# A change to a kernel

A Trainium2 kernel in raw Bass. Each change is traced through the code before it is run; then its result is given, and at the end why.

## The inputs

The reference program's inputs, by name, type and shape:

~~~text
x: float32 [8, 512, 256]
ctx_1024: float32 [8, 512, 256]
L0_attn_w_qkv: float32 [256, 768]
L0_attn_w_proj: float32 [256, 256]
L0_xattn_Wq: float32 [256, 256]
L0_xattn_bq: float32 [256]
L0_xattn_Wk: float32 [256, 256]
L0_xattn_bk: float32 [256]
L0_xattn_Wv: float32 [256, 256]
L0_xattn_bv: float32 [256]
L0_xattn_Wo: float32 [256, 256]
L0_xattn_bo: float32 [256]
L0_ffn_wqkv: float32 [2, 256, 1536]
L0_ffn_q_scale: float32 [2, 64]
L0_ffn_k_scale: float32 [2, 64]
L0_ffn_wo: float32 [2, 512, 256]
L0_ffn_ln_g: float32 [2, 256]
L0_ffn_ln_b: float32 [2, 256]
L0_ffn_w1: float32 [2, 256, 1364]
L0_ffn_b1: float32 [2, 1364]
L0_ffn_w2: float32 [2, 682, 256]
L0_ffn_b2: float32 [2, 256]
~~~

## The kernel

This version passes the check below. Parts that the changes do not touch are left out, as marked.

~~~python
from contextlib import ExitStack
import numpy as np
import concourse.bass as bass
from concourse import mybir
F32 = mybir.dt.float32
F32R = mybir.dt.float32r
BF16 = mybir.dt.bfloat16
ALU = mybir.AluOpType
ACT = mybir.ActivationFunctionType
AX = mybir.AxisListType.X
P = 128
S = 512
# ... lines 13 to 55 left out
FIRST_BATCH = (
    ("tr", 0), ("tr_hi", 0), ("tr", 1), ("tr_hi", 1), ("tr_lo", 0), ("tr_lo", 1), ("rope", 0, 0), ("rope_out", 0, 0), ("mix", 0, 0),
    ("rope", 0, 1), ("rope_out", 0, 1), ("mix", 0, 1), ("rope", 1, 0), ("rope_out", 1, 0), ("mix_sum", 0, 0), ("heads_hi", 0, 0), ("mix_sum", 0, 1),
    ("rope", 1, 1), ("rope_out", 1, 1), ("heads_hi", 0, 1), ("heads_lo", 0, 0), ("heads_lo", 0, 1),
# ... lines 60 to 62 left out
LAST_STEP = (
# ... lines 64 to 68 left out
    (35, "proj", (NV - 3, 0)), (35, "res", (NV - 3, 0)), (35, "stats", (NV - 3, 0)), (35, "rstd", (NV - 3, 0)), (35, "norm", (NV - 3, 0)),
    (37, "proj", (NV - 3, 1)), (37, "res", (NV - 3, 1)), (37, "stats", (NV - 3, 1)), (37, "rstd", (NV - 3, 1)), (37, "norm", (NV - 3, 1)),
    (39, "scale", (NV - 2, 0)), (39, "scale", (NV - 2, 1)), (46, "add_bo", (NV - 1,)),
    (48, "wtr", (0, 0, 0)), (48, "wtr", (0, 0, 1)), (48, "wzero", (0, 0)),
    (49, "wtrh", (0, 0, 0)), (49, "wtrh", (0, 0, 1)), (49, "wtrl", (0, 0, 0)), (49, "wtrl", (0, 0, 1)),
    (50, "out_hi", (NV - 2, 0)), (50, "out_lo", (NV - 2, 0)), (52, "out_hi", (NV - 2, 1)), (52, "out_lo", (NV - 2, 1)),
    (54, "wqk", (0, 0, 0)), (54, "wqk", (0, 0, 1)),
    (54, "proj", (NV - 2, 0)), (54, "res", (NV - 2, 0)), (54, "stats", (NV - 2, 0)), (54, "rstd", (NV - 2, 0)), (54, "norm", (NV - 2, 0)),
    (55, "proj", (NV - 2, 1)), (55, "res", (NV - 2, 1)), (55, "stats", (NV - 2, 1)), (55, "rstd", (NV - 2, 1)), (55, "norm", (NV - 2, 1)),
# ... lines 78 to 81 left out
LAST_BATCH = (
    (-3.146, "inv", ()), (-1.407, "inv_out", ()), (2.196, "spread", ()), (-0.509, "scale", (0,)), (-0.692, "out_hi", (0,)), (-0.177, "scale", (1,)),
    (0.068, "out_lo", (0,)), (-0.011, "out_hi", (1,)), (0.444, "out_lo", (1,)), (0.354, "res", (0,)), (0.923, "stats", (0,)), (1.38, "res", (1,)),
    (1.507, "stats", (1,)), (0.264, "proj", (0,)), (1.375, "rstd", (0,)), (1.431, "proj", (1,)), (2.256, "rstd", (1,)), (1.633, "norm_last", (0,)),
# ... lines 86 to 94 left out
def head_stages():
    out = []
    orders = [(range(0, NB), SELF_ORDER), (range(NB, NV), CROSS_ORDER)]
    lags = [k for _, order in orders for _, _, _, k in order]
# ... lines 99 to 101 left out
    last = {(kind,) + part for _, kind, part in LAST_STEP} | {(kind, NV - 1) + part for _, kind, part in LAST_BATCH} | set(LAST_HEADS)
    places = {}
    def put(step, place, stage):
        places.setdefault(96 * step + place, []).append(stage)
    for step in range(min(lags), NV + max(lags)):
        for batches, order in orders:
            for place, kind, part, k in order:
# ... lines 109 to 112 left out
                if vb == NB - 1 and (kind, part) == ("rope", (1, 1)):
# ... lines 114 to 116 left out
                if vb == NB - 1 and (kind, part) == ("val", (1,)):
# ... lines 118 to 124 left out
        if step == 3:
            put(step, 62, ("fold",))
    for slot, kind, part in LAST_STEP:
        put(NV - 1, 3 * slot + 2, (kind,) + part)
    for n in range(16 * min(lags), 16 * NV + LAG + 1):
        for half in range(2):
            slot = 2 * n + half
            for i in range(2):
                a, b = n, n - LAG
                both = [("score", b // 16, b // 4 % 4, b % 4, half, i), ("amax", a // 16, 4 * (a // 4 % 4) + 2 * i + 1 - half, a % 4)]
                out += [s for s in (both if half == 0 else both[::-1]) if 0 <= s[1] < NV]
                out += places.pop(3 * slot + i, ())
            if half and 0 <= n - LAG - 1 < 16 * NV:
                p = n - LAG - 1
                out.append(("pv", p // 16, p // 4 % 4, p % 4))
# ... lines 140 to 143 left out
WINDOW_ORDER = (
    ("wmax", 0, 0), ("wmax", 1, 0), ("wexp", 3, 1), ("wtr", 0, 0), ("wqn", 1, -1), ("wqkt", 0, -1), ("wtrh", 1, 0), ("wtr", 1, 0), ("wqkt", 1, -1),
    ("wqkl", 1, -1), ("wqkl", 0, -1), ("wqkh", 1, -1), ("wscale", 1, 1), ("wadd", 0, -2), ("wqkh", 0, -1), ("wtrh", 0, 0), ("wrecip", 1, 1),
    ("wpv", 0, 2), ("wv", None, 0), ("wscale", 2, 1), ("wpv", 1, 2), ("chore_lo", None, 1), ("wtrl", 0, 0), ("wtrl", 1, 0), ("woh", None, 2),
    ("wscore", 1, 0), ("wqk", 0, -3), ("wscale", 3, 1), ("wsum", 1, -2), ("wpt", 0, 1), ("wexp", 0, 0), ("wexp", 1, 0), ("wptc", (0, 1), 1),
    ("wqk", 1, -3), ("wvo", 0, -1), ("wol", None, 2), ("wpt", 1, 1), ("wmax", 2, 0), ("wptc", (0, 0), 1), ("wadd", 1, -2), ("chore", None, -3),
    ("wsq", 0, -3), ("wmax", 3, 0), ("wrecip", 0, 0), ("wvo", 1, -1), ("wsum", 0, -3), ("wrot", 0, -3), ("wscale", 0, 0), ("wrot", 1, -3),
    ("wsq", 1, -3), ("wptc", (1, 0), 1), ("wscore", 0, -1), ("wres", None, 2), ("wptc", (1, 1), 1), ("wexp", 2, 0), ("wrn", None, -2),
)
def window_turn(kind, part, L, u):
    if kind == "wvo":
# ... lines 155 to 157 left out
        if part == 0 and 0 <= u < NU:
            return [("wval", L, u)]
# ... lines 160 to 167 left out
def window_stages(L, chores):
# ... lines 169 to 174 left out
    first = min(k for _, _, k in WINDOW_ORDER)
    last = max(k + (BEHIND if kind == "wvo" else 0) for kind, _, k in WINDOW_ORDER)
    for n in range(first + L, NU + last):
        for place, (kind, part, k) in enumerate(WINDOW_ORDER):
            u = n - k
            while seam and seam[0][0] <= n + (place + 0.5) / len(WINDOW_ORDER):
                out.append(seam.pop(0)[1])
            if kind in ("wtr", "wtrh", "wtrl"):
                if n >= 0 and n % 4 == 0 and n // 4 + 1 < NB:
                    out.append((kind, L, n // 4 + 1, part))
            elif kind == "chore":
                if chores:
                    held.append(chores.pop(0))
                    out += held[-1][0]
            elif kind == "chore_lo":
# ... lines 190 to 193 left out
    out += [stage for _, stage in seam]
# ... lines 195 to 199 left out
FIRST_WINDOW = {("wqk", 0, 0, 0), ("wqk", 0, 0, 1)}
def window_first(L):
    if L == 0:
        return [("wzero", 0, 1)]
    return [("wzero", L, k) for k in range(2)] + [(kind, L, 0, half) for kind in ("wtr", "wtrh", "wtrl") for half in range(2)]
def window_fill(L):
    first = min(k for _, _, k in WINDOW_ORDER)
    return [s for kind, part, k in WINDOW_ORDER if k == first and kind not in ("wtr", "wtrh", "wtrl") for s in window_turn(kind, part, L, 0)]
# ... lines 208 to 215 left out
def mlp_stages(L, chores):
    out = [("mout", L, 2), ("mshift", L, 2)]
    for n in range(NB + 2):
        if n == NB:
            out += [("mpart", L, NB - 1, i) for i in range(4)]
        for slot, kind, part, k in MLP_ORDER:
            b = n - k
            if b < 0 or b >= NB:
                continue
            if L == 0 and kind in ("fstat", "frstd", "fnorm", "fstore", "yload", "mres"):
                continue
            if not (kind == "mup" and b == 0 and part[0] < 5 or kind in ("mnorm", "mtr") and b == 1):
                out.append((kind, L, b) + part)
            if L == 0 and kind == "mtail" and b == NB - 1:
                out += window_first(1) + window_fill(1)
# ... lines 231 to 236 stand in the diff
    out += [("load_rot", 1), ("rot", 1)]
    out += mlp_stages(0, [[("load_qkv", 1, 2 * k), ("load_qkv", 1, 2 * k + 1)] for k in range(5)] + [[("split_qkv", 1, k)] for k in range(10)])
    out += [("load_mlp", 1)]
    out += window_stages(1, 3 * [([], [])] + [([("split_mlp", 1, k)], [("split_mlp_lo", 1, k)]) for k in range(14)])
    out += mlp_stages(1, [])
    return out
CROSSED = ("rope", "bias1", "val", "proj", "tr",)
WHOLE = {"rope": 4, "tr": 2}
BANKS = (
    "01245670124567012456701567204156720417204516720451672045617204526417051407514027514620754126075406715240657412067541026754176451"
    "76405176240516742051602156021756024175620147562107456120745612704561270465217046714067145067125460175246014267051420617542601745"
    "26017621076214076251407261540724570245760245176025471602574610275461027564102756412057641267142671042675012476051247152640715246"
# ... lines 249 to 264 left out
def bank_turns(stages):
    turns, n, fills = {}, [0] * 8, [0] * 8
    banks = iter(BANKS)
    def use(key, bank, counted=1):
        n[bank] += 1
        fills[bank] += counted
        turns[key] = (bank, n[bank], fills[bank])
    for s in stages:
        kind, a = s[0], s[1:]
        if s in (("proj", NV - 1, 0), ("proj", NV - 1, 1)):
            use(s, 3)
        elif kind in CROSSED and not (kind in WHOLE and a[0] == 0):
            for k in range(2 if a[-1] == 0 else 0):
                use(s[:-1] + (k,), int(next(banks)))
        elif kind == "maxtr" and len(a) == 3:
            if a[2] == 0:
# ... lines 281 to 286 stand in the diff
        elif kind == "wqk":
            for part in range(2 if a[2] == 0 else 0):
                use(("wqk",) + a[:2] + (part,), part)
        elif kind == "wqkt":
            for part in range(2 if a[2] == 0 else 0):
                use(("wqkt",) + a[:2] + (part,), part)
        elif kind == "wvo":
            if a[2] == 0:
                use(("wval",) + a[:2], 2)
                use(("wout", a[0], a[1] - BEHIND), 3)
        elif kind == "wval":
            use(s, 2)
        elif kind == "wscore":
            for h in range(2):
                use(s + (h,), 4 + h)
        elif kind == "wpt":
            for r in range(2):
                use(s + (r,), 6 + r)
        elif kind == "wpv" and a[2] == 1:
            use(("wo", a[0], a[1]), 3, 0)
        elif kind == "wout":
            use(s, 3)
        elif kind == "mtr":
            use(s, (6 if a[1] else 4) + a[2])
        elif kind == "mup":
            if a[2] < 5:
                use(("gate",) + a, (1, 3 if a[1] else 5)[a[2] % 2])
            use(s, 2 * (a[2] % 2))
        elif kind == "mpart":
            use(("mdown",) + a, 4 + a[2])
        elif kind == "mdown" and a[1] < NB - 1:
            use(s, 4 + a[2] % 2)
    return turns
def last_maxima(vb, half):
    last = {TURNS["amax", vb, h, q][0]: (h, q) for g in range(2 * half, 2 * half + 2) for q in range(4) for h in (4 * g + 1, 4 * g + 3, 4 * g, 4 * g + 2)}
    return last.values()
def places(stages):
    n = {}
    out = {}
# ... lines 326 to 332 stand in the diff
    [f"filled{k}" for k in range(8)] + [f"drained{k}" for k in range(8)] +
    ["ident", "minus_half", "ones_v", "ones", "clear_first", "clear_second", "u_tail", "tab", "bq", "bvo"] +
    [f"x_in{b}" for b in range(NB)] + [f"w_in{k}" for k in range(8)] + [f"x2_out{b}" for b in range(NB)] +
    ["w_hi", "w_lo", "x_hi", "ctx_in", "ctx_lo", "turned", "rope_sum", "heads_hi", "heads_lo", "max_parts", "negmax_in", "pv",
     "ot", "ot_out0", "ot_out1", "oc_in", "sums_in", "recip_rows", "recip_out", "recip_in", "oc_scaled", "oc_hi", "oc_lo", "stats", "mean_var", "var_eps", "rstd", "normed", "normed_last", "x_bo"] +
    [f"rows{s}{t}" for s in range(2) for t in range(2)] +
    [f"crossed_{k}" for k in ("rope", "bias1", "val", "proj", "tr", "wtr", "wqk", "wqkt", "wvo")] +
    ["mask_in", "qks_in", "rot_in", "rot", "cols_in", "u_ones", "xt_zero", "xt_hi"] +
    [f"qkv_in{k}" for k in range(5)] + [f"mlp_in{k}" for k in range(7)] + ["qkv_hi", "qkv_lo", "mlp_hi", "mlp_lo"] +
    ["sq", "q_sumsq", "k_sumsq", "sumsq_max", "rnorm", "q_roped", "k_roped", "k_normed", "qkt_hi", "masked", "expd", "wpv", "recip", "p_scaled", "p_scaled_act", "o_hi"] +
    ["xd_zero", "xs_in0", "xs_in1", "mstats", "mmean", "mvar", "mrstd", "hn", "ht_hi", "ht_lo", "gate5", "u_hi", "u_lo", "y_in", "x_res",
     "fstats", "fmean", "fvar", "frstd", "fnormed", "out"]
)
def build(nc, t):
    with ExitStack() as ctx:
        sem = {n: ctx.enter_context(nc.semaphore("s_" + n)) for n in SEMS}
        PS = ctx.enter_context(nc.psum_tensor("PS", [P, 8, 512], F32))
        X = ctx.enter_context(nc.sbuf_tensor("X", [P, NB, 4, D], F32))
        ident = ctx.enter_context(nc.sbuf_tensor("ident", [P, P], F32))
        mhalf = ctx.enter_context(nc.sbuf_tensor("mhalf", [P, 16], F32))
        def aliases(*tensors):
            with ExitStack() as c:
                return [c.enter_context(nc.sbuf_tensor(*a)) for a in tensors]
# ... lines 356 to 429 left out
        def filled(*stage):
            bank, _, n = TURNS[stage]
            return sem[f"filled{bank}"], n
        def drained(*stage):
            bank, n, _ = TURNS[stage]
            return sem[f"drained{bank}"], n
        def vacant(e, *stage):
            bank, n, _ = TURNS[stage]
# ... lines 438 to 440 left out
        def fills(*stage):
            return sem[f"filled{TURNS[stage][0]}"]
        def drains(*stage):
            return sem[f"drained{TURNS[stage][0]}"]
# ... lines 445 to 489 left out
        def tensor(pe):
            def tr(vb, half):
                if vb < NB:
                    if vb == 0:
                        pe.wait_ge(sem["ident"], 16)
# ... lines 495 to 497 left out
                if vb == 0:
                    bank = vacant(pe, "tr", vb, half)
                    for i in range(4):
                        m = pe.transpose(PS[:, bank, i * P:(i + 1) * P], X[:, vb, i, half * P:(half + 1) * P], ident[:])
                    m.then_inc(fills("tr", vb, half), 1)
# ... lines 503 to 508 left out
                for i in range(4):
                    for r, rows in enumerate(HALVES):
                        k = half ^ r
                        m = pe.transpose(PS[:, TURNS["tr", vb, k][0], i * P + 64 * r:i * P + 64 * r + 64], X[rows, vb % NB, i, k * P:(k + 1) * P], ident[rows, rows])
                        if i == 3:
                            m.then_inc(fills("tr", vb, k) if half else sem["crossed_tr"], 1)
# ... lines 515 to 521 left out
            def project_rows(kind, vb, qk, step):
                if step:
                    crossed(kind, vb, qk, 1)
                for kc in range(2):
                    for n, (a, b) in enumerate(((0, 0), (0, 1), (1, 0))):
                        for r, rows in enumerate(HALVES):
# ... lines 528 to 530 left out
                            if last:
                                m.then_inc(fills(kind, vb, qk, tile) if step else sem["crossed_" + kind], 1)
            def weights_ready(kind, j):
                pe.wait_ge(sem["w_lo"], n_weight(kind, j, 1))
            def rope(vb, qk, tile):
                pe.wait_ge(*drained("tr", vb, 0))
                pe.wait_ge(*drained("tr", vb, 1))
                weights_ready(0, qk)
                if vb == 0:
                    bank = vacant(pe, "rope", vb, qk, tile)
                    project(vb, qk, tile, qk, bank).then_inc(fills("rope", vb, qk, tile), 1)
# ... lines 542 to 545 left out
                project_rows("rope", vb, qk, tile)
            def bias1(vb, qk, tile):
                if qk:
                    pe.wait_ge(sem["ctx_lo"], 2 * (vb - NB) + 2)
                else:
                    pe.wait_ge(*drained("tr", vb, 0))
                    pe.wait_ge(*drained("tr", vb, 1))
# ... lines 553 to 556 left out
                project_rows("bias1", vb, qk, tile)
            def val(vb, step):
# ... lines 559 to 564 left out
                for i in range(2):
                    for kc in range(2):
                        for n, (a, b) in enumerate(((0, 0), (0, 1), (1, 0))):
                            for r, rows in enumerate(HALVES):
# ... lines 569 to 572 left out
                                if last:
                                    m.then_inc(fills("val", vb, half) if step else sem["crossed_val"], 1)
            def fold():
# ... lines 576 to 581 left out
                m.then_inc(fills("fold"), 1)
            def amax(vb, h, qt):
# ... lines 584 to 586 left out
                pe.matmul(PS[:, bank, :], QS[rows, s, h // 2, qt * P:(qt + 1) * P], KS[rows, s, h // 2, :],
                          start=True, stop=True).then_inc(fills("amax", vb, h, qt), 1)
            def maxtr(vb, half):
                pe.wait_ge(sem["max_parts"], 2 * (2 * vb + half + 1))
                bank = vacant(pe, "maxtr", vb, half)
                pe.transpose(PS[0:64, bank, 0:P], f(MB[:, half]).rearrange("p r a n q -> p (r a n q)"), ident[:]).then_inc(fills("maxtr", vb, half), 1)
            def score(vb, g, kt, half, i):
# ... lines 594 to 597 left out
                pe.matmul(PS[:, bank, :], KS[rows, s, pair, kt * P:(kt + 1) * P], QS[rows, s, pair, :],
                          start=True, stop=True).then_inc(fills("score", vb, g, kt, half, i), 1)
            def pv(vb, g, kt):
                if g == 0 and kt == 0:
# ... lines 602 to 604 left out
                    pe.wait_ge(*drained("val", vb, 0))
                    pe.wait_ge(*drained("val", vb, 1))
                for half in range(2):
                    for i in range(2):
                        pe.wait_ge(*drained("score", vb, g, kt, half, i))
# ... lines 610 to 614 left out
                m.then_inc(sem["pv"], 1)
            def project_out_rows(vb, step):
# ... lines 617 to 622 left out
                for i in range(2):
                    for kc in range(2):
                        for n, (a, b) in enumerate(((0, 0), (0, 1), (1, 0))):
                            for r, rows in enumerate(HALVES):
# ... lines 627 to 630 left out
                                if last:
                                    m.then_inc(fills("proj", vb, half) if step else sem["crossed_proj"], 1)
            def proj(vb, half):
# ... lines 634 to 639 left out
                bank = vacant(pe, "proj", vb, half)
# ... lines 641 to 645 left out
                m.then_inc(fills("proj", vb, half), 1)
            def wtr(L, b, half):
                if L:
                    pe.wait_ge(*drained("mdown", 0, b, 3))
                elif b < NB - 1:
# ... lines 651 to 653 left out
                if half == 0:
                    for k in range(2):
                        vacant(pe, "wtr", L, b, k)
                else:
                    crossed("wtr", L, b, 1)
                for i in range(4):
                    for r, rows in enumerate(HALVES):
                        k = half ^ r
                        m = pe.transpose(PS[:, TURNS["wtr", L, b, k][0], i * P + 64 * r:i * P + 64 * r + 64], X[rows, b, i, k * P:(k + 1) * P], ident[rows, rows])
                        if i == 3:
                            m.then_inc(fills("wtr", L, b, k) if half else sem["crossed_wtr"], 1)
            def turned(L, b):
                pe.wait_ge(*drained("wtr", L, b, 0))
                pe.wait_ge(*drained("wtr", L, b, 1))
            def wqk(L, u, step):
                b, i = divmod(u, 4)
                if step:
                    crossed("wqk", L, u, 1)
                else:
# ... lines 673 to 677 left out
                    for part in range(2):
                        vacant(pe, "wqk", L, u, part)
                for kc in range(2):
                    for n, (x, w) in enumerate(((0, 0), (0, 1), (1, 0))):
                        for r, rows in enumerate(HALVES):
# ... lines 683 to 685 left out
                            if last:
                                m.then_inc(fills("wqk", L, u, part) if step else sem["crossed_wqk"], 1)
            def wval(L, u):
# ... lines 689 to 691 left out
                vacant(pe, "wval", L, u)
# ... lines 693 to 695 left out
                m.then_inc(fills("wval", L, u), 1)
            def wvo(L, u, step):
                b, i = divmod(u, 4)
                o = u - BEHIND
                if step:
                    crossed("wvo", L, u, 1)
                else:
                    if o == 0:
                        pe.wait_ge(sem["qkv_lo"], 10 * L + 10)
                    vacant(pe, "wval", L, u)
# ... lines 706 to 710 left out
                for k in range(12):
                    for r, rows in enumerate(HALVES):
                        if step == r:
# ... lines 714 to 716 left out
                            done = fills("wval", L, u)
                        else:
                            c, x, w = outputs[k]
                            m = pe.matmul(PS[:, 3, 0:D], OTr[rows, x, c], WOF[rows, c, w], start=step == k == 0, stop=step == 1 and k == 11)
                            done = fills("wout", L, o)
                        if k == 11:
                            m.then_inc(done if step else sem["crossed_wvo"], 1)
            def wqkt(L, u, step):
                if step:
                    crossed("wqkt", L, u, 1)
                else:
                    pe.wait_ge(sem["q_roped"], tile(L, u))
                    pe.wait_ge(sem["k_normed"], tile(L, u))
                    for part in range(2):
                        vacant(pe, "wqkt", L, u, part)
                for c in range(4):
                    for r, rows in enumerate(HALVES):
                        part = step ^ r
                        m = pe.transpose(PS[:, part, c * P + 64 * r:c * P + 64 * r + 64], RA[rows, u % 2, part, c * P:(c + 1) * P], ident[rows, rows])
                        if c == 3:
                            m.then_inc(fills("wqkt", L, u, part) if step else sem["crossed_wqkt"], 1)
            def wscore(L, u, g):
                i = u % 4
                k0 = 0 if i else P
                if g == 0:
                    pe.wait_ge(*drained("wqkt", L, u, 0))
                    pe.wait_ge(*drained("wqkt", L, u, 1))
                for h in range(2):
                    vacant(pe, "wscore", L, u, g, h)
                keys = slice((i - 1) * P if i else 0, (i + 1) * P)
                for m in range(2):
                    hp = 2 * g + m
                    for n, (q, k) in enumerate(((0, 0), (0, 1), (1, 0))):
                        for h, rows in enumerate(HALVES):
                            last = pe.matmul(PS[:, 4 + h, 256 * m + k0:256 * m + 256], QN[rows, u % 2, q, hp], kT[rows, hp, k, keys], start=n == 0, stop=n == 2)
                            if m == 1 and n == 2:
                                last.then_inc(fills("wscore", L, u, g, h), 1)
            def wpt(L, u, g):
# ... lines 755 to 757 left out
                for r in range(2):
                    vacant(pe, "wpt", L, u, g, r)
                for hh in range(4):
                    for j in js:
                        for r, rows in enumerate(HALVES):
                            at = 64 * (2 * hh + j)
                            m = pe.transpose(PS[:, 6 + r, at:at + 64], PB[rows, u % 2, 4 * g + hh, j * P:(j + 1) * P], ident[rows, rows])
                            if hh == 3 and j == 1:
                                m.then_inc(fills("wpt", L, u, g, r), 1)
            def wpv(L, u, g):
                i = u % 4
                js = (0, 1) if i else (1,)
                pe.wait_ge(*drained("wval", L, u))
                if g == 0:
                    vacant(pe, "wo", L, u)
                for r in range(2):
                    pe.wait_ge(*drained("wpt", L, u, g, r))
# ... lines 775 to 780 left out
                m.then_inc(sem["wpv"], 1)
            def wout(L, u):
# ... lines 783 to 788 left out
                m.then_inc(fills("wout", L, u), 1)
            def mtr(L, b, half):
                pe.wait_ge(sem["hn"], 2 * (NB * L + b) + half + 1)
                bank = vacant(pe, "mtr", L, b, half)
                for i in range(4):
                    m = pe.transpose(PS[:, bank, i * P:(i + 1) * P], HN[:, b % 2, i, half * P:(half + 1) * P], ident[:])
                m.then_inc(fills("mtr", L, b, half), 1)
            def up_group(L, b, w, bank):
                for kc in range(2):
                    m = terms(PS[:, bank, :], [W1[:, kc, k, w * P:(w + 1) * P] for k in range(2)],
                              [HT[:, b % 2, kc, k] for k in range(2)], pe, kc == 0, kc == 1)
                return m
            def mup(L, b, c):
                if c == 0:
                    if b == 0:
                        pe.wait_ge(sem["mlp_lo"], 14 * L + 14)
                    pe.wait_ge(sem["ht_lo"], 2 * (NB * L + b) + 2)
                if c < 5:
                    bank = vacant(pe, "gate", L, b, c)
# ... lines 808 to 813 stand in the diff
                bank = vacant(pe, "mdown", L, b, i)
                for c in range(5):
                    terms(PS[:, bank, 0:D], [UR[b % 2][:, c, k, i * P:(i + 1) * P] for k in range(2)],
                          [W2[:, c, k] for k in range(2)], pe, c == 0, False)
            def mdown(L, b, i):
                if b < NB - 1:
                    mpart(L, b, i)
                if i == 0:
                    pe.wait_ge(sem["u_tail"], NB * L + b + 1)
# ... lines 823 to 829 stand in the diff
                    does[s[0]](*s[1:])
        def scalar(act):
            def split_w(kind, j):
                for kc in range(2):
                    raw, hi, _ = weight_source(kind, j, kc)
                    act.wait_ge(sem[f"w_in{2 * j + kc}"], 16 * (kind + 1))
                    act.copy(hi, raw).then_inc(sem["w_hi"], 1)
            def tr_hi(vb, half):
                act.wait_ge(*filled("tr", vb, half))
                if vb and half == 0:
                    act.wait_ge(*filled("val", vb - 1, 0))
                    act.wait_ge(*filled("val", vb - 1, 1))
                act.copy(xT[:, half, 0], PS[:, TURNS["tr", vb, half][0], :]).then_inc(sem["x_hi"], 1)
            def ctx_hi(vb, kc):
                act.wait_ge(sem["ctx_in"], 16 * (vb - NB + 1))
                for tile in range(2):
                    act.wait_ge(*filled("bias1", vb, 0, tile))
                act.copy(xT[:, kc, 0], tab[:, kc]).then_inc(sem["x_hi"], 1)
            def rope_out(vb, qk, tile):
                act.wait_ge(*filled("rope", vb, qk, tile))
                if vb:
                    act.wait_ge(sem["heads_lo"], n_split(vb - 1, qk, tile))
                act.activation(TM[:, qk, 2 * tile], PS[:, TURNS["rope", vb, qk, tile][0], :], ACT.Copy, scale=1.0 if qk else 0.25).then_inc(
                    drains("rope", vb, qk, tile), 1)
            def bias1_out(vb, qk, tile):
                if vb == NB:
                    act.wait_ge(sem["bq"], 16)
                act.wait_ge(*filled("bias1", vb, qk, tile))
                act.wait_ge(sem["heads_lo"], n_split(vb - 1, qk, tile))
                act.activation(TM[:, qk, tile], PS[:, TURNS["bias1", vb, qk, tile][0], :], ACT.Identity,
                               bias=bq[:, 2 * qk + tile:2 * qk + tile + 1]).then_inc(drains("bias1", vb, qk, tile), 1)
            def heads_hi(vb, qk, tile):
# ... lines 862 to 864 left out
                else:
                    act.wait_ge(*drained("bias1", vb, qk, tile))
# ... lines 867 to 869 left out
            def val_out(vb, half):
                if vb == 0:
                    act.wait_ge(sem["ones_v"], 1)
                if vb >= 2 and half == 0:
                    act.wait_ge(sem["pv"], 16 * (vb - 1))
                act.wait_ge(*filled("val", vb, half))
                src = PS[:, TURNS["val", vb, half][0], :].rearrange("p (t h d) -> p t h d", t=2, d=16)
                for i in range(2):
                    m = act.copy(VP[:, vb % 2, 2 * half + i, :, 0:16], src[:, i])
                m.then_inc(drains("val", vb, half), 1)
            def negmax(vb, half):
                act.wait_ge(*filled("maxtr", vb, half))
                if vb or half:
                    act.wait_ge(sem["negmax_in"], 16 * (2 * vb + half))
                act.activation(NM[0:64], PS[0:64, TURNS["maxtr", vb, half][0], 0:P], ACT.Copy, scale=-1.0).then_inc(drains("maxtr", vb, half), 1)
            def score(vb, g, kt, half, i):
                act.wait_ge(*filled("score", vb, g, kt, half, i))
                n = 16 * vb + 4 * g + kt
                if n >= 2 and half == 0 and i == 0:
                    act.wait_ge(sem["pv"], n - 1)
                act.activation(PT[:, kt % 2, 2 * i + half], PS[:, TURNS["score", vb, g, kt, half, i][0], :], ACT.Exp).then_inc(
                    drains("score", vb, g, kt, half, i), 1)
            def ot(vb, g):
                act.wait_ge(sem["pv"], 16 * vb + 4 * g + 4)
# ... lines 894 to 899 left out
            def split_qkv(L, k):
                if L:
                    hi, _, raw, _ = qkv_source(k)
                    act.wait_ge(sem[f"qkv_in{k // 2}"], 32 * (L + 1))
                    act.copy(hi, raw).then_inc(sem["qkv_hi"], 1)
            def split_mlp(L, k):
                hi, _, raw, _ = mlp_source(k)
                act.wait_ge(sem[f"mlp_in{k // 2}"], 32 * (L + 1))
                act.copy(hi, raw).then_inc(sem["mlp_hi"], 1)
            def wtrh(L, b, half):
                act.wait_ge(*filled("wtr", L, b, half))
                if b >= 2:
                    act.wait_ge(*filled("wval", L, 4 * (b - 2) + 3))
                elif L:
                    act.wait_ge(*filled("mtr", 0, NB - 1, 1))
                act.copy(XT[:, b % 2, half, 0, half:half + S], PS[:, TURNS["wtr", L, b, half][0], :]).then_inc(sem["xt_hi"], 1)
            def wsq(L, u, part):
                act.wait_ge(*filled("wqk", L, u, part))
                if part:
                    act.wait_ge(sem["q_sumsq"], tile(L, u))
                elif tile(L, u) > 1:
                    act.wait_ge(sem["k_sumsq"], tile(L, u) - 1)
                act.activation(SQ[:], PS[:, part, :], ACT.Square).then_inc(sem["sq"], 1)
            def wv(L, u):
                act.wait_ge(*filled("wval", L, u))
                if u >= 3:
                    act.wait_ge(sem["wpv"], nth("wpv", L, u - 3, 1))
                act.copy(V[:, u % 4], PS[:, 2, :]).then_inc(drains("wval", L, u), 1)
            def wqkh(L, u, part):
                act.wait_ge(*filled("wqkt", L, u, part))
                src = PS[:, part, :].rearrange("p (c t) -> p c t", t=P)
                if u >= 2 + part:
                    for h in range(2):
                        act.wait_ge(*filled("wscore", L, u - 2 - part, 1, h))
                act.copy(natural(u, part)[0], src).then_inc(sem["qkt_hi"], 1)
            def wexp(L, u, hp):
                k0 = 0 if u % 4 else P
                if hp % 2:
                    act.wait_ge(*drained("wscore", L, u, hp // 2, 1))
# ... lines 939 to 946 left out
            def wptc(L, u, g, r):
                src = PS[:, 6 + r, :].rearrange("p (m b q) -> p m b q", m=2, b=4)
                dst = PTB[:, 2 * g:2 * g + 2, :, 64 * r:64 * r + 64]
                act.wait_ge(*filled("wpt", L, u, g, r))
                if u:
                    act.wait_ge(sem["wpv"], nth("wpv", L, u - 1, g))
                if u % 4:
                    act.copy(dst, src).then_inc(drains("wpt", L, u, g, r), 1)
                else:
                    for m in range(2):
                        c = act.copy(dst[:, m, 1:4:2], src[:, m, 1:4:2])
                    c.then_inc(drains("wpt", L, u, g, r), 1)
# ... lines 959 to 966 left out
            def woh(L, u):
                act.wait_ge(sem["wpv"], nth("wpv", L, u, 1))
# ... lines 969 to 971 left out
            def mtr(L, b, half):
                bank, n = TURNS["mtr", L, b, half][0], 2 * (NB * L + b) + half
# ... lines 974 to 984 left out
            def mup(L, b, c):
                q, n = c % 2, P if c < 5 else 62
                if c < 5:
                    act.wait_ge(*filled("gate", L, b, c))
                    gate, bias, done = PS[:, TURNS["gate", L, b, c][0], :], cols[:, L, 5 + c:6 + c], drains("gate", L, b, c)
# ... lines 990 to 994 left out
                elif b:
# ... lines 996 to 1008 left out
            does = dict(wscale=wscale, split_w=split_w, tr_hi=tr_hi, ctx_hi=ctx_hi, rope_out=rope_out, bias1_out=bias1_out, heads_hi=heads_hi, val_out=val_out,
# ... lines 1010 to 1014 left out
        def vector(dve):
# ... lines 1016 to 1026 left out
            def tr_lo(vb, half):
                bank = TURNS["tr", vb, half][0]
                dve.wait_ge(sem["x_hi"], n_xhi(vb, half))
                dve.tensor_tensor(xT[:, half, 1], PS[:, bank, :], f(xT[:, half, 0]), ALU.subtract).then_inc(drains("tr", vb, half), 1)
            def mix(vb, qk, tile):
                if vb == 0:
# ... lines 1033 to 1035 left out
                    dve.wait_ge(*drained("rope", vb, qk, tile))
# ... lines 1037 to 1052 left out
            def amax(vb, h, qt):
                dve.wait_ge(*filled("amax", vb, h, qt))
                c = 4 * (h % 2) + h % 8 // 2
                dve.tensor_reduce(MX[:, vb % 2, h // 8, qt, c:c + 1], PS[:, TURNS["amax", vb, h, qt][0], :], AX, ALU.max).then_inc(
                    drains("amax", vb, h, qt), 1)
            def fold():
                dve.wait_ge(*filled("fold"))
                dve.tensor_tensor(bb[:, 1], PS[:, TURNS["fold",][0], 0:D], bb[:, 1], ALU.add).then_inc(drains("fold"), 1)
# ... lines 1061 to 1065 left out
            def res(vb, half):
                b = vb % NB
                xx = X[:, b, 2 * half:2 * half + 2]
                dve.wait_ge(*filled("proj", vb, half))
                if vb >= NB:
                    dve.wait_ge(sem["x_bo"], vb - NB + 1)
                dve.tensor_tensor(xx, PS[:, TURNS["proj", vb, half][0], :].rearrange("p (t d) -> p t d", t=2), xx, ALU.add).then_inc(
                    drains("proj", vb, half), 1)
            def stats(vb, half):
                n, T = 2 * vb + half, LNT[:, half]
                dve.wait_ge(*drained("proj", vb, half))
# ... lines 1077 to 1097 left out
            def split_qkv(L, k):
                if L == 0:
                    hi, lo, raw, _ = qkv_source(k)
# ... lines 1101 to 1104 left out
            def wzero(L, k):
                if L:
                    dve.wait_ge(*filled("mtr", 0, NB - 1, 1))
                elif k:
                    dve.wait_ge(sem["pv"], 16 * NV)
# ... lines 1110 to 1112 left out
            def wtrl(L, b, half):
                dve.wait_ge(sem["xt_hi"], nth("wtrh", L, b, half))
                hi, lo = (XT[:, b % 2, half, k, half:half + S] for k in range(2))
                dve.tensor_tensor(lo, PS[:, TURNS["wtr", L, b, half][0], :], f(hi), ALU.subtract).then_inc(drains("wtr", L, b, half), 1)
            def wrot(L, u, part):
# ... lines 1118 to 1123 left out
                if u >= 2:
                    dve.wait_ge(*filled("wqkt", L, u - 2, part))
# ... lines 1126 to 1132 left out
                m.then_inc(drains("wqk", L, u, part), 1)
# ... lines 1134 to 1136 left out
            def wadd(L, u, part):
                if part:
                    dve.wait_ge(*drained("wqk", L, u, 1))
                    dve.tensor_tensor(RA[:, u % 2, 1], RA[:, u % 2, 1], RB[:, 1], ALU.add).then_inc(sem["k_roped"], 1)
            def wqkl(L, u, part):
# ... lines 1142 to 1145 left out
                m.then_inc(drains("wqkt", L, u, part), 1)
            def wmax(L, u, hp):
                k0 = 0 if u % 4 else P
                g, m = divmod(hp, 2)
                if m == 0:
                    for h in range(2):
                        dve.wait_ge(*filled("wscore", L, u, g, h))
                    if u >= 2:
                        for r in range(2):
                            dve.wait_ge(*filled("wpt", L, u - 2, g, r))
# ... lines 1156 to 1159 left out
                for h in range(2):
                    hh = 2 * hp + h
                    done = drains("wscore", L, u, g, h) if m else sem["masked"]
# ... lines 1163 to 1195 left out
            def mnorm(L, b, half):
                s = b % 2
                T = ST[:, s]
                if half == 0:
                    dve.wait_ge(sem["mrstd"], NB * L + b + 1)
                    if b == 1:
                        dve.wait_ge(*filled("wval", L, NU - 1))
# ... lines 1203 to 1222 left out
            def split_mlp_lo(L, k):
                if k == 13:
                    hi, lo, raw, _ = mlp_source(k)
# ... lines 1226 to 1229 left out
            def mones(L):
                dve.wait_ge(sem["wpv"], nth("wpv", L, NU - 1, 1))
# ... lines 1232 to 1263 left out
            does = dict(begin=begin, split_w=split_w, tr_lo=tr_lo, mix=mix, mix_sum=mix_sum, heads_lo=heads_lo, amax=amax, fold=fold, inv=inv, res=res, stats=stats, norm_last=norm_last, rot=rotations, split_qkv=split_qkv, wzero=wzero,
# ... lines 1265 to 1269 left out
        def gpsimd(pool):
# ... lines 1271 to 1281 left out
            def mix(vb, qk, tile):
# ... lines 1283 to 1287 left out
                pool.wait_ge(*drained("rope", vb, qk, tile))
# ... lines 1289 to 1309 left out
            def maxrows(vb, half):
                src = MX[:, vb % 2, half].rearrange("p q (r n) -> p r n q", r=2)
                hi, lo = (MB[:, half, :, k] for k in range(2))
                for h, qt in last_maxima(vb, half):
                    pool.wait_ge(*drained("amax", vb, h, qt))
                if vb:
                    pool.wait_ge(*filled("maxtr", vb - 1, half))
# ... lines 1317 to 1350 left out
            def add_bo(vb):
                if vb == NB:
                    pool.wait_ge(*drained("fold"))
                for half in range(2):
                    pool.wait_ge(*filled("tr", vb, half))
# ... lines 1356 to 1358 left out
            def split_qkv(L, k):
                if L:
                    hi, lo, raw, _ = qkv_source(k)
                    pool.wait_ge(sem["qkv_hi"], 10 + k + 1)
                    pool.tensor_tensor(lo, raw, f(hi), ALU.subtract).then_inc(sem["qkv_lo"], 1)
            def split_mlp_lo(L, k):
                if k < 13:
                    hi, lo, raw, _ = mlp_source(k)
# ... lines 1367 to 1375 left out
            def wadd(L, u, part):
                if part == 0:
                    pool.wait_ge(*drained("wqk", L, u, 0))
# ... lines 1379 to 1425 left out
            does = dict(begin=begin, split_w=split_w, mix=mix, mix_sum=mix_sum, heads_lo=heads_lo, ctx_lo=ctx_lo, maxrows=maxrows, scale=scale,
# ... lines 1427 to 1431 left out
        def sync(sp):
            def load_x(b):
                sp.dma_start(X[:, b], t["x"][b].rearrange("(t p) d -> p t d", p=P)).then_inc(sem[f"x_in{b}"], 16)
            def begin():
                sp.dma_start(ident[:], t["c_ident"]).then_inc(sem["ident"], 16)
                load_x(0)
            def load_w(kind, j):
                if kind == 1 and j == 0:
                    for tile in range(2):
                        sp.wait_ge(*filled("rope", NB - 1, 1, tile))
                if kind == 1 and j == 2:
                    for half in range(2):
                        sp.wait_ge(*filled("val", NB - 1, half))
                for kc in range(2):
                    raw = weight_source(kind, j, kc)[0]
                    sp.dma_start(raw, t[f"{'sx'[kind]}_{'qkvo'[j]}"][kc * P:(kc + 1) * P, :]).then_inc(sem[f"w_in{2 * j + kc}"], 16)
# ... lines 1448 to 1472 left out
            def stack(vb, half):
                s = vb % 2
                sp.wait_ge(sem["heads_lo"], 4 * vb + 4 if vb < NB else 4 * vb + 3 + half)
                if vb >= 2:
                    sp.wait_ge(*filled("score", vb - 2, 2 * half + 1, 3, 1, 1))
# ... lines 1478 to 1482 left out
            def negmax_out(vb, half):
                sp.wait_ge(*drained("maxtr", vb, half))
# ... lines 1485 to 1510 left out
            def spread(vb):
                sp.wait_ge(sem["recip_out"], 16 * (vb + 1))
                if vb:
                    for half in range(2):
                        sp.wait_ge(*filled("proj", vb - 1, half))
# ... lines 1516 to 1519 left out
            def load_qkv(L, piece):
# ... lines 1521 to 1525 left out
                for k in range(10) if piece is None else (piece,):
                    _, _, raw, src = qkv_source(k)
                    sp.dma_start(raw, src(L)).then_inc(sem[f"qkv_in{k // 2}"], 16)
            def load_mlp(L):
# ... lines 1530 to 1533 left out
                for k in range(14):
                    _, _, raw, src = mlp_source(k)
                    sp.dma_start(raw, src(L)).then_inc(sem[f"mlp_in{k // 2}"], 16)
            def load_consts():
                for half in range(2):
                    sp.wait_ge(*filled("val", NV - 1, half))
# ... lines 1540 to 1545 left out
            def load_rot(L):
                if L:
                    for part in range(2):
                        sp.wait_ge(*drained("wqk", 0, NU - 1, part))
# ... lines 1550 to 1558 left out
            def mshift(L, b):
                s = b % 2
                if b < 2:
                    sp.wait_ge(*filled("wval", L, NU - 5))
# ... lines 1563 to 1572 left out
            does = dict(begin=begin, load_w=load_w, loads=loads, load_x=load_x, load_bias=load_bias, stack_first=stack_first, load_ctx=load_ctx, stack=stack, negmax_out=negmax_out, ot_out=ot_out, collect=collect,
# ... lines 1574 to 1670 left out
~~~

## The check

Each version is built for the chip and then run in the instruction-level simulator with its race detector on. The run must end, and the outputs must be finite and agree with the reference within bounds. A version can fail by a data race, a semaphore race, a deadlock, NaN or inf, wrong values, a read of memory that it has not written, or a refusal by the build. The simulator fills memory that was never written with NaN and refuses most reads of bytes that still belong to an earlier tile.

## Change 1, to the kernel above

~~~diff
--- before.py
+++ after.py
@@ -231,6 +231,25 @@
             if kind == "mup" and slot % 2 and chores:
                 out += chores.pop(0)
     return out
+WARM = {
+    ("rope", 0, 0, 0): (7, 10),
+    ("val", 0, 0): (4, 18),
+    ("amax", 0, 1, 0): (6, 6),
+    ("wqk", 0, 1, 0): (3, 12),
+    ("wqkt", 0, 0, 0): (3, 13),
+    ("wqk", 0, 2, 0): (3, 6),
+    ("wqkt", 0, 1, 0): (3, 4),
+    ("wqk", 1, 2, 0): (3, 13),
+    ("wqkt", 1, 1, 0): (3, 13),
+    ("wqk", 1, 3, 0): (3, 6),
+}
+def warmed(stages):
+    out = []
+    for s in stages:
+        if s in WARM:
+            out.append(("warm",) + s)
+        out.append(s)
+    return out
 def all_stages():
     out = [("begin",), ("load_w", 0, 0), ("load_w", 0, 1), ("loads",), ("load_w", 0, 2), ("load_w", 0, 3), ("load_x", 1), ("split_w", 0, 0), ("split_w", 0, 1)] + head_stages() + list(LAST_HEADS) + window_first(0)
     out += window_stages(0, 8 * [([], [])] + [([("split_mlp", 0, k)], [("split_mlp_lo", 0, k)]) for k in range(14)])
@@ -281,6 +300,9 @@
                 use(s[:-1], int(next(banks)))
         elif kind in ("tr", "rope", "bias1", "val", "maxtr", "proj", "amax", "fold", "score"):
             use(s, int(next(banks)))
+        elif kind == "warm":
+            bank = WARM[s[1:]][0]
+            turns[s] = (bank, n[bank], fills[bank])
         elif kind == "wtr":
             for half in range(2 if a[2] == 0 else 0):
                 use(("wtr",) + a[:2] + (half,), (6 if a[1] else 0) + half)
@@ -326,7 +348,7 @@
     for s in stages:
         n[s[0]] = out[s] = n.get(s[0], 0) + 1
     return out
-STAGES = all_stages()
+STAGES = warmed(all_stages())
 PLACES = places(STAGES)
 TURNS = bank_turns(STAGES)
 SEMS = (
@@ -808,6 +830,12 @@
                     up_group(L, b, 5 + c, bank).then_inc(fills("gate", L, b, c), 1)
                 bank = vacant(pe, "mup", L, b, c)
                 up_group(L, b, c if c < 5 else 10, bank).then_inc(fills("mup", L, b, c), 1)
+            def warm(*before):
+                bank, n, _ = TURNS[("warm",) + before]
+                if n:
+                    pe.wait_ge(sem[f"drained{bank}"], n)
+                for k in range(WARM[before][1]):
+                    pe.transpose(PS[:, bank, 0:P], ident[:], ident[:])
             def mpart(L, b, i):
                 if i == 0:
                     pe.wait_ge(sem["u_lo"], 5 * (NB * L + b) + 5)
@@ -823,7 +851,7 @@
                 bank = TURNS["mdown", L, b, i][0]
                 m = pe.matmul(PS[:, bank, 0:D], UR[b % 2][:, 5, 0, i * P:(i + 1) * P], W2[:, 5, 1], start=False, stop=True)
                 m.then_inc(fills("mdown", L, b, i), 1)
-            does = dict(wvo=wvo, tr=tr, rope=rope, bias1=bias1, val=val, fold=fold, amax=amax, maxtr=maxtr, score=score, pv=pv, proj=proj, wtr=wtr, wqk=wqk, wval=wval, wqkt=wqkt, wscore=wscore, wpt=wpt, wpv=wpv,
+            does = dict(warm=warm, wvo=wvo, tr=tr, rope=rope, bias1=bias1, val=val, fold=fold, amax=amax, maxtr=maxtr, score=score, pv=pv, proj=proj, wtr=wtr, wqk=wqk, wval=wval, wqkt=wqkt, wscore=wscore, wpt=wpt, wpv=wpv,
                         wout=wout, mtr=mtr, mup=mup, mpart=mpart, mdown=mdown)
             for s in STAGES:
                 if s[0] in does:
~~~

### Trace

1. Hunks in order.
- `WARM` and `warmed`: ten `("warm",)+s` stages, each put directly before its key stage.
- `bank_turns`: a warm stage records `(bank, n[bank], fills[bank])` and counts no use.
- `STAGES = warmed(all_stages())`.
- New PE function `warm`: wait `drained{bank}` >= n if n is nonzero, then up to 18 fp32 transposes of `ident` into `PS[:, bank, 0:P]`, with no increment.
- `does` gains `warm`. Banks touched: 7, 4, 6 and 3 (seven times).

2. Names and operands. `s[1:]` of `("warm","rope",0,0,0)` is the key `("rope",0,0,0)`, and `does[s[0]](*s[1:])` passes the same tuple as `before`, so `WARM[before]` resolves. `places` counts the kind "warm" separately, so no other kind's count moves. The transposes read SBUF [128,128] fp32 and write 512 bytes of one PSUM bank, which is legal for TensorE.

3. Is `ident` loaded before the first warm? `tr(0,0)` executes `pe.wait_ge(sem["ident"], 16)`, and `FIRST_BATCH` puts `("tr",0)` ahead of `("rope",0,0)`. The load is complete.

4. Rope warm, bank 7. `BANKS` begins 0,1,2,4,5,6,7. The two `tr` of batch 0 take 0 and 1, and rope takes 2,4,5,6 (batch 0 is in `WHOLE`). At the warm n[7]=0, so no wait is issued. Nobody has used bank 7, and its next writer is PE again. Matmuls complete in program order, so that write order holds.

5. Val warm, bank 4. If the val stage follows the four ropes, n[4]=1, owned by `rope(0,0,1)`. The warm waits `drained4 >= 1`, incremented by `rope_out`, whose input PE has already filled. Could a crossed stage have registered bank 4 without filling it? With this sequence `val` takes 7 and 0, after the warm has recorded its turn. The amax warm on bank 6 likewise covers `rope(0,1,1)`. The exact places of these stages are in omitted lines, so the count rests on the printed order.

6. Do the warms disturb accumulation flags? A transpose clears or sets bits in its own bank only. The next group in that bank must open with `start=True`; the printed matmuls do so. A partial sum is harmed only if one is open, which matters for bank 3.

7. Who owns bank 3 in the head phase? The printed `BANKS` rows contain digits 0,1,2,4,5,6,7 and no 3. `bank_turns` has no branch for `pv`; `pv` increments `sem["pv"]`, not `filled3`. The `pv` matmuls must write PSUM, and all seven other banks rotate under the counters. So bank 3 is the `pv` accumulator, read by ACT's `ot(vb, g)` after `act.wait_ge(sem["pv"], 16 * vb + 4 * g + 4)`. The output lines of both are omitted; the allocation leaves no other bank. These accesses are absent from `n[3]`, `filled3` and `drained3`.

8. Where does the first bank 3 warm fall? `("wqk",0,1,0)` has k=-3, so u=n+3=1 gives n=-2. At n=-3 the same entry gives u=0, already in `FIRST_WINDOW` and issued from `LAST_STEP`. `wtr` requires n>=0; `wqkt` at k=-1 requires n>=-1. `window_first(0)` is only `wzero`, which is DVE. So, apart from `proj(NV-2,1)` at slot 55 of `LAST_STEP`, the printed PE stream goes from the last `pv(NV-1,3,3)` to this warm with no PE stage between. The contents of `LAST_HEADS` are not printed.

9. What is n there? The first counted uses of bank 3 are `proj(NV-1,0)` and `proj(NV-1,1)`, which come from `LAST_BATCH` at seam times 0.264 and 1.431. Both follow n=-2. So n[3]=0, `if n:` is false, and the warm issues no wait.

10. Does another wait order it after `ot(NV-1,3)`? The `vacant` waits of `wqk(0,1,0)` need `wrot(0,0,part)`, which DVE runs at n=-3 after `inv` at -3.146; `inv` depends on the denominators obtained from `ot`. That chain would close the question, but it belongs to `wqk`, which stands after the warm: `out.append(("warm",) + s)` precedes `out.append(s)`. PE therefore writes columns 0:128 of bank 3 soon after its last `pv`, while ACT may still be reading that result. The last `pv` increment says that the product is written, not that it has been read. The Trainium skill's PSUM page says that a TensorE write and a ScalarE read in one bank and quadrant at once is a collision and that hardware does not arbitrate.

11. Could the final `pv` already imply the read? No: `ot(NV-1,3)` waits `pv` = 16*NV, which that same final `pv` supplies. The read must come after it.

12. Other bank 3 warms of layer 0. `wqkt(0,0,0)` and `wqk(0,2,0)` lie at n=-1 and `wqkt(0,1,0)` at n=0, place 5, about 0.1, before 0.264. All follow `wqk(0,1,0)`, whose wait on `wrot(0,0)` orders them behind `inv` and so behind `ot`. `wpv(0,0,0)` starts at n=2, so no open accumulation is hit.

13. Layer 1 warms. `wqk(1,2,0)` is at n=-1, `wqkt(1,1,0)` and `wqk(1,3,0)` at n=0. n[3] counts layer 0's `wo`, `wout` and the gate uses at `3 if a[1]`, all filled earlier in PE order. The first layer 1 `wpv` is at n=2. No unfilled use is counted, so neither deadlock nor clobbering appears.

14. Weighing. Deadlock finds no support: no warm seen waits for a use filled after it. The one unclosed access is the warm before `wqk(0,1,0)`: it relies on `drained3` with n=0, though bank 3 still holds the last attention output. A race detector should report PE's write against ACT's read of bank 3; wrong values would be the later symptom. The remaining doubt is an omitted PE stage in `LAST_HEADS` that waits on `ot`. The forecast is a data race.

Verdict before the run: it fails with a data race (chance of passing: 22 in 100).

### Result

The version failed with a data race.

~~~text
PsumBankConflict: PSUM bank conflict (core 0): PE WRITE(PS) and the earlier Activation READ(PS) both use PSUM bank 3, partitions 0-31, and nothing orders them: the earlier instruction is Activation instruction #1408 and engine PE is only synchronized with Activation instructions through #1407.
Prior Instruction I-29674 : ACT TensorCopy wait:S[s_ot_out1]>=496 out=[dt.float32@OT_set+512:[[1024, 128], [1, 512]]] in=[dt.float32@PS_set+1536:[[4096, 128], [1, 512]]]  update:S[s_ot]++1
Current Instruction I-11541 :  PE Matmult out=[dt.float32@PS_set+1536:[[4096, 128], [1, 128]]] in=[dt.float32@ident_set:[[128, 128], [1, 128]], dt.float32@ident_set:[[128, 128], [1, 128]]] start_tensor_calc=True stop_tensor_calc=True is_transpose=True tile_size=(128, 128) tile_position=(0, 0) 
~~~

## Trying a fix

Steps 7 to 10 found this fault. The ACT TensorCopy, Activation instruction #1408, reads bank 3 and increments `s_ot`; PE, synchronized only through #1407, overwrites it. The repair can give the warm of zero `n` a wait for the last `ot`, whose count is likely `4 * NV`.

~~~diff
--- before.py
+++ after.py
@@ -835,4 +835,6 @@
                 if n:
                     pe.wait_ge(sem[f"drained{bank}"], n)
+                elif bank == 3:
+                    pe.wait_ge(sem["ot"], 4 * NV)
                 for k in range(WARM[before][1]):
                     pe.transpose(PS[:, bank, 0:P], ident[:], ident[:])
~~~

The new wait is met only when the last attention copy out of bank 3 has completed, so the PE write follows the read. That copy depends on `pv` and an earlier `ot_out1`, neither of which needs a later PE stage. The count rests on one increment per `ot` over four groups, which the wait for 496, or 31 earlier odd copies, fits if `NV` is 16. A wrong count would hang, and the layer 1 warms remain untested. Chance of passing: 88 in 100.

The patched version passed the check.

The run confirms that the added wait orders the warm after the last copy out of bank 3, and that `4 * NV` can be reached; nothing was run on a chip. The patch cures the fault and keeps all ten warms, but the first bank 3 warm can no longer overlap that copy. The count was a guess at left-out lines. "A wrong count would hang" holds only for one too high; one too low could leave the race.

## Why change 1 failed

The rule comes from the message, and the Trainium skill's PSUM page agrees: accesses by two engines to one bank and quadrant must be ordered, whether or not a use counter knows of them. Before the change the next printed writers of bank 3 were the two `proj` stages of `NV - 1`, which likely came after the attention output through the operands they wait for.

A chip could be harmed if the two accesses meet: the page gives `PSUM_COLLISION` and mostly wrong reads, and a late read would also find columns 0:128 overwritten (not run).

The trace in hindsight. The forecast was right, by the right cause. Steps 7 to 10 decided it, and their conclusion holds. Recounted: seven of the ten entries used bank 3; `wqk(0,1,0)` falls at n=-2; place 5 at n=0 comes before 0.264.

The first result settles that bank 3 is read by the ACT copy that updates `s_ot`, and that no left-out PE stage supplies the wait. Step 7 inferred the bank by elimination; steps 5, 8 and 10 leaned on left-out lines for stage order, `LAST_HEADS` and the dependence of `inv`. All seven bank 3 warms, the layer 1 warms cleared in step 13 among them, stay on bank 3 in the patched version, which passed.

To carry over. When filler matmuls are added with a wait taken from a bank's use counter, check whether every user of that bank is counted; a count of 0 on a bank reserved for an accumulator means no wait, and waits in the stage that follows come too late.
